# A change to a kernel

A Trainium2 kernel in raw Bass. Each change is traced through the code before it is run; then its result is given, and at the end why.

## The inputs

From the reference program:

~~~python
kernel_name = 'mk_adj_preln_d2_adj_r2_984c3d'
~~~

The reference program's inputs, by name, type and shape:

~~~text
x: float32 [32, 256, 128]
adj: float32 [256, 256]
L0_gnn_W1: float32 [256, 128]
L0_gnn_b1: float32 [256]
L0_gnn_g1: float32 [256]
L0_gnn_be1: float32 [256]
L0_gnn_W2: float32 [128, 256]
L0_gnn_b2: float32 [128]
L0_gnn_g2: float32 [128]
L0_gnn_be2: float32 [128]
L1_gnn_Wg0: float32 [128, 128]
L1_gnn_bg0: float32 [128]
L1_gnn_Wg1: float32 [128, 128]
L1_gnn_bg1: float32 [128]
L1_gnn_Wih: float32 [4, 512, 128]
L1_gnn_Whh: float32 [4, 512, 128]
L1_gnn_bih: float32 [4, 512]
L1_gnn_bhh: float32 [4, 512]
~~~

## The kernel

This version passes the check below. Parts that the changes do not touch are left out, as marked.

~~~python
import concourse.bass as bass
from concourse import mybir
from contextlib import ExitStack
F32 = mybir.dt.float32
F32R = mybir.dt.float32r
ALU = mybir.AluOpType
ACT = mybir.ActivationFunctionType
AX = mybir.AxisListType
P = 128
KIB = 1024
def gnn_lstm_kernel(nc, x, adj, W1, b1, g1, be1, W2, b2, g2, be2,
                    Wg0, bg0, Wg1, bg1, Wih, Whh, bih, bhh, out):
    B, N, D = x.shape
    TT = N // P
    HH = W1.shape[0] // P
    GB = 4
    NG = B // GB
    GC = GB * N
    BANK = 512
    CHUNKS = NG // 2
    CB = 2 * GB
    SKIP = Wih.shape[0]
    GATES = Wih.shape[1] // P
    RG = TT * GB
    EPS = 1e-5
    R_B1, R_G1, R_BE1 = 0, HH, 2 * HH
    R_B2, R_G2, R_BE2 = 3 * HH, 3 * HH + 1, 3 * HH + 2
    R_BIH = 3 * HH + 3
    R_BHH = R_BIH + SKIP * GATES
    ROWS = R_BHH + SKIP * GATES
    ctx = ExitStack()
    with ctx:
        base = -(-nc.sbuf_base // 64) * 64
        def row_bytes(shape):
            n = 4
            for d in shape[1:]:
                n *= d
            return n
        def at(name, shape, dt, offset):
            return nc.alloc_sbuf_tensor_at(name, shape, dt, offset=base + offset)
        NMAT = 2 * SKIP - 1
        HALF = NG // 2
        AT_X, AT_Z, AT_Z2, AT_WL, AT_Y, AT_S, AT_R, AT_SMALL = (
            k * KIB for k in (0, 32, 96, 128, 156, 164, 180, 196))
        x_row = at("x_row", [P, TT, B, D], F32, AT_X)
        z1 = at("z1", [P, HH, NG, GC], F32, AT_Z)
        h_hi = at("h_hi", [P, NG, GC], F32R, AT_Z)
        h_lo = at("h_lo", [P, NG, GC], F32R, AT_Z + 32 * KIB)
# ... lines 49 to 59 left out
        raw_bg = at("raw_bg", [P, 2, D], F32, AT_Z2 + 30 * KIB)
        raw_v = at("raw_v", [ROWS, D], F32, AT_Z2 + 31 * KIB)
        normed2 = at("normed2", [P, 2, TT, GB, D], F32, AT_Z2)
        w1_hi = at("w1_hi", [P, HH, P], F32R, AT_Z2 + 22 * KIB)
        w1_lo = at("w1_lo", [P, HH, P], F32R, AT_Z2 + 23 * KIB)
        adj_t = at("adj_t", [P, TT, N], F32, AT_Z2 + 24 * KIB)
        mid_hi = at("mid_hi", [P, HALF, BANK], F32R, AT_Z2)
        mid_lo = at("mid_lo", [P, HALF, BANK], F32R, AT_Z2 + 8 * KIB)
        cell = at("cell", [P, HALF, BANK], F32, AT_Z2 + 16 * KIB)
        o_row = at("o_row", [P, 2, TT, GB, D], F32, AT_Z2 + 24 * KIB)
        wl_hi = at("wl_hi", [P, NMAT, GATES, P], F32R, AT_WL)
        wl_lo = at("wl_lo", [P, NMAT, GATES, P], F32R, AT_WL + NMAT * 2 * KIB)
        normed = at("normed", [P, 2, TT, GB, D], F32, AT_Y)
        y_col = at("y_col", [P, 2, GC], F32, AT_Y)
        s_hi = at("s_hi", [P, 2, GC], F32R, AT_S)
        s_lo = at("s_lo", [P, 2, GC], F32R, AT_S + 8 * KIB)
        r_hi = at("r_hi", [P, 2, GC], F32R, AT_R)
        r_lo = at("r_lo", [P, 2, GC], F32R, AT_R + 8 * KIB)
        h_sum = at("h_sum", [P, 2, GC], F32, AT_R + 8 * KIB)
        gate = at("gate", [P, HALF, GATES, BANK], F32, AT_Y)
        st1 = at("st1", [P, HH, 2 * NG, 6], F32, AT_R + 15 * KIB)
        st2 = at("st2", [P, 2 * NG, 6], F32, AT_Y)
        w2_t = at("w2_t", [P, HH, P], F32, AT_R + 14 * KIB)
        raw_a = at("raw_a", [P, TT, N], F32, AT_Z + 48 * KIB)
        a_norm = at("a_norm", [P, TT, N], F32, AT_Z + 50 * KIB)
# ... lines 85 to 90 left out
        def sb(name, shape, dt=F32):
            t = at(name, shape, dt, small["at"])
            small["at"] += -(-row_bytes(shape) // 32) * 32
            return t
# ... lines 95 to 116 left out
        ps = ctx.enter_context(nc.psum_tensor("ps", [P, 8, BANK], F32))
        def both(first):
            return ps[:, first:first + 2, :].rearrange("p a c -> p (a c)")
        def sem(name):
            return ctx.enter_context(nc.semaphore(name))
        ld_adj, ld_w1, ld_w, ld_vec, ld_bg, ld_lstm = (sem(n) for n in ("ld_adj", "ld_w1", "ld_w", "ld_vec", "ld_bg", "ld_lstm"))
        LOADS = [(0, GB), (GB, GB)] + [(c * CB, CB) for c in range(1, CHUNKS)]
# ... lines 124 to 131 left out
        wl_ps, wl_head, wl_done = sem("wl_ps"), sem("wl_head"), sem("wl_done")
# ... lines 133 to 141 left out
        y_ready, y_ps, x1_ready = sem("y_ready"), sem("y_ps"), sem("x1_ready")
        n_ready, n_head, n_tail = sem("n_ready"), sem("n_head"), sem("n_tail")
        agg2_ps, agg2_head, agg2_tail = (sem(n) for n in ("agg2_ps", "agg2_head", "agg2_tail"))
        r_ps, r_head, r_tail = sem("r_ps"), sem("r_head"), sem("r_tail")
        u_ps, u_head, u_tail = sem("u_ps"), sem("u_head"), sem("u_tail")
        h_ps, h_head, h_tail = sem("h_ps"), sem("h_head"), sem("h_tail")
        gates_ps = sem("gates_ps")
        ig_ready, f_ready, o_ready = sem("ig_ready"), sem("f_ready"), sem("o_ready")
        c_ready, tc_ready, h_done = sem("c_ready"), sem("tc_ready"), sem("h_done")
        sum_ready = sem("sum_ready")
        out_ps, row_ready = sem("out_ps"), sem("row_ready")
        out_done = [sem(f"out_done{k}") for k in range(2)]
        def act_tiles(g):
            return RG // 2 if g < 2 else RG // 4
        LN_ROWS = [(first // CB, slice(first % CB // GB * RG, (first % CB + graphs) // GB * RG)) for first, graphs in LOADS]
        STEPS = []
        for w in range(1, SKIP + 1):
            count = N // w
# ... lines 160 to 163 left out
        LAST = len(STEPS) - 1
        BEHIND = (0, 0, 0, 0)
        TURN = (0, 1, 2, 3)
        ROWS_AFTER, ROWS_APART = 5, 2
# ... lines 168 to 181 left out
        AT_END = [g for g, _ in due]
        ORDER += [(g, None) for g in AT_END]
        assert [g for g, n in ORDER if n is None] == list(range(NG))
        UNIT = {}
        for g, n in ORDER:
            if n is not None:
                UNIT[g, n] = len(UNIT)
        def row_banks(g):
            if g in AT_END:
                first = 2 * (AT_END.index(g) % 4)
                return first, first + 1
            return 1, 5
        POOL_SUMS = NG - 2
        def slot_done(g, n):
            if n:
                return UNIT[g, n - 1] + 1
            return UNIT[g - HALF, LAST] + 1 if g >= HALF else 0
        def seq(t, g, w, s, first, count):
            v = t[:, g, :].rearrange("p (t b) -> p t b", b=GB)
            lo = first * w + s
            return v[:, lo:lo + (count - 1) * w + 1:w, :]
        block = ctx.enter_context(nc.Block())
        @block.sync
        def _(sp):
            def load_x(n):
                first, graphs = LOADS[n]
                for t in range(TT):
                    sp.dma_start(x_row[:, t, first:first + graphs, :],
                                 x[first:first + graphs, t * P:(t + 1) * P, :].rearrange("b p d -> p b d")
                                 ).then_inc(ld_x[n], 16)
            sp.dma_start(raw_a[:, :, :], adj.rearrange("(t p) m -> p t m", p=P)).then_inc(ld_adj, 16)
            load_x(0)
            load_x(1)
            sp.dma_start(raw_1[:, :, :], W1.rearrange("(k p) d -> p k d", p=P)).then_inc(ld_w1, 16)
            for n in range(2, len(LOADS)):
                load_x(n)
            for n in range(len(LOADS)):
                sp.wait_ge(ld_x[n], 16 * TT)
                sp.sem_inc(x_landed, 1)
            sp.dma_start(raw_2[:, :], W2).then_inc(ld_w, 16)
            sp.dma_start(raw_g[:, 0, :], Wg0).then_inc(ld_w, 16)
            sp.dma_start(raw_g[:, 1, :], Wg1).then_inc(ld_w, 16)
            for w in range(SKIP):
                sp.dma_start(raw_l[:, w, :, :], Wih[w].rearrange("(q p) d -> p q d", p=P)).then_inc(ld_lstm, 16)
            for w in range(1, SKIP):
                sp.dma_start(raw_l[:, SKIP + w - 1, :, :], Whh[w].rearrange("(q p) d -> p q d", p=P)).then_inc(ld_lstm, 16)
            sp.wait_ge(const_ready, 5)
            for q in (0, 32, 64):
                for layer, v in ((0, bg0), (1, bg1)):
                    sp.dma_start(raw_bg[q:q + 1, layer, :], v.rearrange("(k p) -> k p", p=P)).then_inc(ld_bg, 16)
            for k in range(2):
                sp.sem_inc(out_done[k], 16 * TT)
            with sp.Fori(0, CHUNKS) as i:
                for k in range(2):
                    sp.wait_ge(row_ready, 2 * i + k + 1)
                    for t in range(TT):
                        sp.dma_start(out[bass.ds(i * CB + k * GB, GB), t * P:(t + 1) * P, :].rearrange("b p d -> p b d"),
                                     o_row[:, k, t, :, :]).then_inc(out_done[k], 16)
            for k in range(2):
                sp.wait_ge(out_done[k], 16 * TT * (CHUNKS + 1))
        @block.gpsimd
        def _(pool):
            pool.memset(ident[:, :], 0.0).then_inc(const_ready, 1)
            pool.wait_ge(const_ready, 1)
            pool.affine_select(out=ident[:, :], in_=ident[:, :], compare_op=ALU.not_equal, fill=1.0,
                               base=0, pattern=[[-1, P]], channel_multiplier=1).then_inc(const_ready, 1)
            pool.memset(raw_bg[:, :, :], 0.0).then_inc(const_ready, 1)
            pool.memset(ones[:, :], 1.0).then_inc(const_ready, 1)
            pool.memset(rs_rows[:, :].bitcast(F32), 0.0).then_inc(const_ready, 1)
            pool.memset(powers[:, :], -0.5).then_inc(const_ready, 1)
            pool.wait_ge(const_ready, 6)
            links = {"value": 0}
            def link(instruction):
                links["value"] = links["value"] + 1
                instruction.then_inc(pstep, 1)
                pool.wait_ge(pstep, links["value"])
            def root(n, dst, v):
                pool.wait_ge(var_ready, n + 1)
                pool.tensor_tensor(dst, v, powers[:, 0:v.shape[-1]], ALU.pow).then_inc(root_ready, 1)
            def layernorm_stats(n, stats, temps, rstd_, shift_):
                even, odd = stats[:, :, 1], stats[:, :, 4]
                mean2, diff, both_, sq, v4, less_mean2 = temps
                half_r = both_
                pool.wait_ge(st_ready, n + 1)
                pool.tensor_tensor(mean2, even, odd, ALU.add)
                pool.tensor_tensor(diff, even, odd, ALU.subtract)
                link(pool.tensor_tensor(both_, stats[:, :, 2], stats[:, :, 5], ALU.add))
                pool.tensor_tensor(sq, diff, diff, ALU.mult)
                pool.tensor_scalar(less_mean2, mean2, -1.0, None, ALU.mult)
                link(pool.tensor_scalar(v4, both_, 4.0 / D, 4.0 * EPS, ALU.mult, ALU.add))
                link(pool.tensor_tensor(v4, v4, sq, ALU.add))
                link(pool.tensor_tensor(half_r, v4, powers[:, 0:v4.shape[-1]], ALU.pow))
                pool.tensor_tensor(shift_, less_mean2, half_r, ALU.mult)
                pool.tensor_scalar(rstd_, half_r, 2.0, None, ALU.mult).then_inc(stat_ready, 1)
                pool.wait_ge(stat_ready, n + 1)
            def normalise(dst, n, g, rstd_, shift_):
                k = g % 2
                if g >= 2:
                    pool.wait_ge(n_head, n - 1)
                    pool.wait_ge(n_tail, n - 1)
                for m in range(RG - act_tiles(g)):
                    t, b = divmod(m, GB)
                    last = pool.tensor_scalar(dst[:, k, t, b, :], x_row[:, t, g * GB + b, :],
                                              rstd_[:, m:m + 1], shift_[:, m:m + 1], ALU.mult, ALU.add)
                last.then_inc(n_ready, 1)
            root(0, deg[:, 4, :], deg[:, 3, :])
            for n, (first, graphs) in enumerate(LOADS):
# ... lines 289 to 291 left out
                for g in range(first // GB, (first + graphs) // GB):
                    rows = slice(g % 2 * RG, (g % 2 + 1) * RG)
                    normalise(normed, g, g, rstd1[:, c, rows], shift1[:, c, rows])
            root(1, bnt[:, 1, 0:HH], bnt[:, 0, 0:HH])
            root(2, bnt[:, 1, 0:1], bnt[:, 0, 0:1])
            for g in range(NG):
                k = g % 2
                layernorm_stats(len(LOADS) + g, lnst[:, k, :, :], [lnt[:, k, t, :] for t in range(6)], rstd[:, k, :], shift[:, k, :])
                normalise(normed2, NG + g, g, rstd[:, k, :], shift[:, k, :])
            for g in range(POOL_SUMS):
                pool.wait_ge(h_done, UNIT[g, LAST] + 1)
                if g >= 2:
                    pool.wait_ge(out_ps, g - 1)
                pool.tensor_tensor(h_sum[:, g % 2, :], h_hi[:, g, :].bitcast(F32), h_lo[:, g, :].bitcast(F32),
                                   ALU.add).then_inc(sum_ready, 1)
        @block.tensor
        def _(pe):
            def three(dst, w_hi, w_lo, m_hi, m_lo, start, stop):
                pe.matmul(dst, w_hi, m_hi, start=start, stop=False, skip_group_check=True)
                pe.matmul(dst, w_hi, m_lo, start=False, stop=False, skip_group_check=True)
                return pe.matmul(dst, w_lo, m_hi, start=False, stop=stop, skip_group_check=True)
            def aggregate(k, a_hi, a_lo, done):
                for b in range(GB):
                    for m in range(TT):
                        rows = slice((m * GB + b) * D, (m * GB + b + 1) * D)
                        last = three(ps[:, 2 * k + b // 2, (b % 2) * N:(b % 2 + 1) * N], s_hi[:, k, rows], s_lo[:, k, rows],
                                     a_hi[:, m, :], a_lo[:, m, :], m == 0 and b % 2 == 0, m == TT - 1)
                last.then_inc(done, 1)
# ... lines 320 to 351 left out
            pe.wait_ge(ld_vec, 16 * 8)
            pe.wait_ge(z1_sb, 2 + 2 * NG)
            pe.transpose(ps[:, 5, 0:ROWS], raw_v[:, :], ident[0:ROWS, 0:ROWS]).then_inc(setup_ps, 1)
            pe.wait_ge(ld_w, 48)
# ... lines 356 to 361 left out
            def transpose_lstm(first, count):
                for n in range(first, first + count):
                    for q in range(GATES):
                        last = pe.transpose(ps[:, n % 4, q * P:(q + 1) * P], raw_l[:, n, q, :], ident[:, :])
                    last.then_inc(wl_ps, 1)
            pe.wait_ge(ld_lstm, 16 * NMAT)
            transpose_lstm(0, 4)
            pe.wait_ge(setup_sb, 4)
            pe.wait_ge(rs_read, 1)
            with pe.Fori(0, CHUNKS) as i:
                for k in range(2):
# ... lines 373 to 376 left out
                            last = pe.matmul(ps[:, 4 + 2 * k + c, :], w2_t[:, hh, :],
                                             z1[:, hh, 2 * i + k, c * BANK:(c + 1) * BANK],
                                             start=hh == 0, stop=hh == HH - 1)
                    last.then_inc(z2_ps, 1)
            pe.wait_ge(wl_done, 4)
            transpose_lstm(4, NMAT - 4)
            def rows_again(k):
                for t in range(TT):
                    for b in range(GB):
                        last = pe.transpose(ps[:, 4 + 2 * k + t, b * D:(b + 1) * D],
                                            y_col[:, k, b * N + t * P:b * N + (t + 1) * P], ident[:, :])
                last.then_inc(y_ps, 1)
            for k in range(2):
                pe.wait_ge(y_ready, k + 1)
                rows_again(k)
            def graph_layers(i, more):
                for k in range(2):
                    pe.wait_ge(n_tail, NG + 2 * i + k + 1)
                    aggregate(k, adj_hi, adj_lo, agg2_ps)
                    if more:
                        pe.wait_ge(y_ready, 2 * i + 2 + k + 1)
                        pe.wait_ge(h_tail, 2 * i + k + 1)
                        rows_again(k)
                for k in range(2):
                    pe.wait_ge(agg2_tail, 2 * i + k + 1)
                    for c in range(2):
                        dst = ps[:, 2 * k + c, :]
                        for n in range(2):
                            pe.matmul(dst[:, n * N:(n + 1) * N], bg_r[:, 0, :], rs_rows[:, :], start=n == 0, stop=False,
                                      skip_group_check=True)
                        cols = slice(c * BANK, (c + 1) * BANK)
                        last = three(dst, wg_hi[:, 0, :], wg_lo[:, 0, :], s_hi[:, k, cols], s_lo[:, k, cols], False, True)
                    last.then_inc(r_ps, 1)
                for k in range(2):
                    pe.wait_ge(r_tail, 2 * i + k + 1)
                    if more:
                        pe.wait_ge(x1_ready, 2 * i + 2 + k + 1)
                    else:
                        pe.wait_ge(h_tail, 2 * i + k + 1)
                    for n in range(GB * TT):
                        cols = slice(n * P, (n + 1) * P)
                        dst = ps[:, 4 + 2 * k + n // 4, (n % 4) * P:(n % 4 + 1) * P]
                        pe.matmul(dst, r_hi[:, k, cols], wg_hi[:, 1, :], start=True, stop=False, skip_group_check=True)
                        pe.matmul(dst, r_hi[:, k, cols], wg_lo[:, 1, :], start=False, stop=False, skip_group_check=True)
                        last = pe.matmul(dst, r_lo[:, k, cols], wg_hi[:, 1, :], start=False, stop=True, skip_group_check=True)
                    last.then_inc(u_ps, 1)
                for k in range(2):
                    pe.wait_ge(u_tail, 2 * i + k + 1)
                    for c in range(2):
                        for n in range(2):
                            pe.matmul(ps[:, 4 + 2 * k + c, n * N:(n + 1) * N], bg_r[:, 1, :], rs_rows[:, :],
                                      start=n == 0, stop=False, skip_group_check=True)
                    for b in range(GB):
                        for m in range(TT):
                            cols = slice(b * N + m * P, b * N + (m + 1) * P)
                            last = three(ps[:, 4 + 2 * k + b // 2, (b % 2) * N:(b % 2 + 1) * N],
                                         s_hi[:, k, cols], s_lo[:, k, cols],
                                         adj_hi[:, m, :], adj_lo[:, m, :], False, m == TT - 1)
                    last.then_inc(h_ps, 1)
            with pe.Fori(0, CHUNKS - 1) as i:
                graph_layers(i, True)
            graph_layers(CHUNKS - 1, False)
            def unit(k, g, n):
                w, s, first, count = STEPS[n]
                cols, q = count * GB, g % HALF
                x_hi, x_lo = (seq(t, g, w, s, first, count) for t in (h_hi, h_lo))
                gates = (0, 2, 1, 3) if s else (0, 2, 3)
                if s == 0 and w > 1:
                    pe.wait_ge(h_done, slot_done(g, n))
                for f in gates:
                    last = three(ps[:, 4 * k + f, 0:cols], wl_hi[:, w - 1, f, :], wl_lo[:, w - 1, f, :],
                                 x_hi, x_lo, True, s == 0)
                if s:
                    pe.wait_ge(h_done, slot_done(g, n))
                    m_hi, m_lo = mid_hi[:, q, 0:cols], mid_lo[:, q, 0:cols]
                    for f in gates:
                        last = three(ps[:, 4 * k + f, 0:cols], wl_hi[:, SKIP + w - 2, f, :],
                                     wl_lo[:, SKIP + w - 2, f, :], m_hi, m_lo, False, True)
                last.then_inc(gates_ps, 1)
            def rows_out(g):
                pe.wait_ge(sum_ready, g + 1)
                v = h_sum[:, g % 2, :].rearrange("p (t b) -> p b t", b=GB)
                for t in range(TT):
                    for b in range(GB):
                        last = pe.transpose(ps[:, row_banks(g)[t], b * D:(b + 1) * D], v[:, b, t * P:(t + 1) * P], ident[:, :])
                last.then_inc(out_ps, 1)
            pe.wait_ge(h_tail, 2 + NG)
            held = {}
            for g, n in ORDER:
                if n is None:
                    banks_ = row_banks(g)
                else:
                    k = UNIT[g, n] % 2
                    banks_ = [4 * k + f for f in ((0, 1, 2, 3) if STEPS[n][1] else (0, 2, 3))]
                units_read = max((held[bank][0] for bank in banks_ if bank in held), default=0)
                rows_read = max((held[bank][1] for bank in banks_ if bank in held), default=0)
                if units_read:
                    pe.wait_ge(o_ready, units_read)
                if rows_read:
                    pe.wait_ge(row_ready, rows_read)
                if n is None:
                    rows_out(g)
                else:
                    unit(k, g, n)
                for bank in banks_:
                    unit_, rows_ = held.get(bank, (0, 0))
                    held[bank] = (unit_, g + 1) if n is None else (UNIT[g, n] + 1, rows_)
        @block.scalar
        def _(act):
# ... lines 486 to 492 left out
            def normalise(dst, n, i, k, rstd_, shift_, tiles):
                for m in range(RG - tiles, RG):
                    t, b = divmod(m, GB)
                    last = act.activation(dst[:, k, t, b, :], x_row[:, t, i * CB + (k * GB + b), :], ACT.Identity,
                                          bias=shift_[:, m:m + 1], scale=rstd_[:, m:m + 1])
                last.then_inc(n_act, 1)
                act.wait_ge(n_act, n + 1)
            def normalise_1(i, k, tiles):
                n = 2 * i + k
                rows = slice(k * RG, (k + 1) * RG)
                normalise(normed, n, i, k, rstd1[:, i, rows], shift1[:, i, rows], tiles)
            def normalise_2(i, k, tiles):
                n = 2 * i + k
                act.wait_ge(stat_ready, len(LOADS) + n + 1)
                normalise(normed2, NG + n, i, k, rstd[:, k, :], shift[:, k, :], tiles)
            def rows_head(src, n, k):
                act.wait_ge(n_ready, n + 1)
                act.activation(s_hi[:, k, :], src[:, k, :, :, :].rearrange("p t b d -> p (t b d)"),
                               ACT.Relu).then_inc(n_head, 1)
            for k in range(2):
                act.wait_ge(stat_ready, k + 1)
                normalise_1(0, k, act_tiles(k))
                rows_head(normed, k, k)
            def first_half(i, more):
                def hidden(k, hh):
                    act.wait_ge(z1_ps, 2 * (2 * i + k) + hh + 1)
                    act.activation(z1[:, hh, 2 * i + k, :], both(4 + 2 * hh), ACT.Copy).then_inc(z1_sb, 1)
                def next_tiles(k):
                    act.wait_ge(stat_ready, i + 3)
                    act.wait_ge(n_tail, 2 * i + k + 1)
                    normalise_1(i + 1, k, act_tiles(2))
# ... lines 524 to 539 left out
            first_half(CHUNKS - 1, False)
            def lstm_head(n, bank):
                act.wait_ge(wl_ps, n + 1)
                act.activation(wl_hi[:, n, :, :].rearrange("p q c -> p (q c)"), bank, ACT.Copy).then_inc(wl_head, 1)
            act.wait_ge(bn1_ready, 1)
            with act.Fori(0, CHUNKS) as i:
# ... lines 546 to 550 left out
                lstm_head(i, ps[:, i, :])
            for n in range(4, NMAT):
                lstm_head(n, ps[:, n % 4, :])
            act.wait_ge(bn2_ready, 1)
            def batchnormed(i, k):
                act.activation(y_col[:, k, :], z2[:, 2 * i + k, :], ACT.Identity,
                               bias=sh_a[:, 2:3], scale=sc_a[:, 2:3]).then_inc(y_ready, 1)
            def graph_layers(i, more):
                if more:
                    for k in range(2):
                        act.wait_ge(y_ps, 2 * i + k + 1)
                        batchnormed(i + 1, k)
                for k in range(2):
                    act.wait_ge(agg2_ps, 2 * i + k + 1)
                    act.activation(s_hi[:, k, :], both(2 * k), ACT.Copy).then_inc(agg2_head, 1)
                for k in range(2):
                    act.wait_ge(r_ps, 2 * i + k + 1)
                    act.activation(r_hi[:, k, :], both(2 * k), ACT.Relu).then_inc(r_head, 1)
                for k in range(2):
                    act.wait_ge(u_ps, 2 * i + k + 1)
                    act.activation(s_hi[:, k, :], both(4 + 2 * k), ACT.Copy).then_inc(u_head, 1)
                for k in range(2):
                    if more:
                        normalise_2(i + 1, k, act_tiles(2))
                    act.wait_ge(h_ps, 2 * i + k + 1)
                    if more:
                        rows_head(normed2, NG + 2 * i + 2 + k, k)
                    act.activation(h_hi[:, 2 * i + k, :].rearrange("p (t b) -> p t b", b=GB),
                                   both(4 + 2 * k).rearrange("p (b t) -> p t b", b=GB), ACT.Relu).then_inc(h_head, 1)
            for k in range(2):
                batchnormed(0, k)
            for k in range(2):
                normalise_2(0, k, act_tiles(k))
                rows_head(normed2, NG + k, k)
            with act.Fori(0, CHUNKS - 1) as i:
                graph_layers(i, True)
            graph_layers(CHUNKS - 1, False)
            def tanh_c(u, q, cols):
                act.wait_ge(c_ready, u + 1)
                act.activation(gate[:, q, 2, 0:cols], cell[:, q, 0:cols], ACT.Tanh).then_inc(tc_ready, 1)
            before = None
            for g, n in ORDER:
                if n is None:
# ... lines 594 to 599 left out
                for f in (0, 2, 1, 3) if s else (0, 2, 3):
                    if f == 0:
                        act.wait_ge(gates_ps, u + 1)
                        if slot_done(g, n):
                            act.wait_ge(h_done, slot_done(g, n))
                    col = (w - 1) * GATES + f
                    last = act.activation(gate[:, q, f, 0:cols], ps[:, 4 * (u % 2) + f, 0:cols],
# ... lines 607 to 617 left out
        def _(dve):
# ... lines 619 to 621 left out
            def link(instruction):
                links["value"] = links["value"] + 1
                instruction.then_inc(step, 1)
                dve.wait_ge(step, links["value"])
            def split(head, tail, src):
                link(dve.tensor_copy(head, src))
                return dve.tensor_tensor(tail, src, head.bitcast(F32), ALU.subtract)
            def rows_tail(src, n, k):
                dve.wait_ge(n_head, n + 1)
                dve.scalar_tensor_tensor(out=s_lo[:, k, :], in0=src[:, k, :, :, :].rearrange("p t b d -> p (t b d)"),
                                         scalar=0.0, in1=s_hi[:, k, :].bitcast(F32), op0=ALU.max,
                                         op1=ALU.subtract).then_inc(n_tail, 1)
            def row_stats(i, k):
                for t in range(TT):
                    for b in range(GB):
                        last = dve.bn_stats(lnst[:, k, t * GB + b, :], x_row[:, t, i * CB + (k * GB + b), :])
                last.then_inc(st_ready, 1)
            def batchnorm_affine(n, stats, first, width, rows, done):
                for k, s in enumerate(stats):
                    last = dve.bn_aggr(mv[:, first + k, :], s)
                link(last)
                mean, var = mv[:, first:first + width, 0], mv[:, first:first + width, 1]
                v, root, mu, d = (bnt[:, t, 0:width] for t in range(4))
                scale, shift_ = sc_a[:, first:first + width], sh_a[:, first:first + width]
                dve.tensor_scalar(v, var, EPS, None, ALU.add).then_inc(var_ready, 1)
                if n == 1:
                    dve.wait_ge(setup_ps, 4)
                    link(dve.tensor_copy(vec[:, :], ps[:, 5, 0:ROWS]))
                bias, gamma, beta = (vec[:, r:r + width] for r in rows)
                link(dve.tensor_tensor(mu, mean, bias, ALU.add))
                link(dve.tensor_tensor(d, bias, mu, ALU.subtract))
                dve.wait_ge(root_ready, n + 1)
                link(dve.tensor_tensor(scale, root, gamma, ALU.mult))
                link(dve.tensor_tensor(d, d, scale, ALU.mult))
                dve.tensor_tensor(shift_, d, beta, ALU.add).then_inc(done, 1)
            row, col, diag, total, dinv = (deg[:, k, :] for k in range(5))
            dve.wait_ge(const_ready, 5)
# ... lines 659 to 681 left out
            def load_stats(n, c, first, graphs):
                dve.wait_ge(x_landed, n)
                for b in range(first, first + graphs):
                    for t in range(TT):
                        m = (b // GB * TT + t) * GB + b % GB
                        last = dve.bn_stats(lnst1[:, c, m, :], x_row[:, t, c * CB + b, :])
                return last
# ... lines 689 to 697 left out
            rows_tail(normed, 0, 0)
            load_stats(3, 1, 0, CB).then_inc(st_ready, 1)
            rows_tail(normed, 1, 1)
            load_stats(4, 2, 0, CB).then_inc(st_ready, 1)
            def first_half(i, more, stats_too):
                def hidden_stats(k, hh):
                    dve.wait_ge(z1_sb, 2 + 2 * (2 * i + k) + hh + 1)
                    for c in range(2):
                        dve.bn_stats(st1[:, hh, 2 * (2 * i + k) + c, :],
                                     z1[:, hh, 2 * i + k, c * BANK:(c + 1) * BANK]).then_inc(step, 1)
# ... lines 708 to 711 left out
                if stats_too:
                    load_stats(len(LOADS), CHUNKS - 1, 0, CB).then_inc(st_ready, 1)
                if more:
                    rows_tail(normed, 2 * i + 2, 0)
# ... lines 716 to 743 left out
            split(wg_hi[:, :, :], wg_lo[:, :, :], raw_g[:, :, :])
            def lstm_tail(n, bank):
                dve.wait_ge(wl_head, n + 1)
                dve.tensor_tensor(wl_lo[:, n, :, :].rearrange("p q c -> p (q c)"), bank,
                                  wl_hi[:, n, :, :].rearrange("p q c -> p (q c)").bitcast(F32),
                                  ALU.subtract).then_inc(wl_done, 1)
            with dve.Fori(0, CHUNKS) as i:
                for k in range(2):
# ... lines 752 to 757 left out
                    if k == 0:
                        lstm_tail(i, ps[:, i, :])
            links["value"] = links["value"] + NG * 2
            dve.wait_ge(step, links["value"])
            batchnorm_affine(2, [st2[:, :, :]], HH, 1, (R_B2, R_G2, R_BE2), bn2_ready)
            for n in range(4, NMAT):
                lstm_tail(n, ps[:, n % 4, :])
            def add_rows(i, k):
                dve.wait_ge(y_ps, 2 * i + k + 1)
                g4 = x_row[:, :, bass.ds(i * CB + k * GB, GB), :]
                dve.tensor_tensor(g4, ps[:, 4 + 2 * k:6 + 2 * k, :].rearrange("p t (b d) -> p t b d", b=GB), g4,
                                  ALU.add).then_inc(x1_ready, 1)
            def graph_layers(i, more):
                for k in range(2):
                    if more and k:
                        dve.wait_ge(x1_ready, 2 * i + 2 + k)
                    dve.wait_ge(agg2_head, 2 * i + k + 1)
                    dve.tensor_tensor(s_lo[:, k, :], both(2 * k), s_hi[:, k, :].bitcast(F32),
                                      ALU.subtract).then_inc(agg2_tail, 1)
                    if more and k:
                        row_stats(i + 1, 0)
                    if more and k == 0:
                        add_rows(i + 1, 0)
                for k in range(2):
                    if more and k:
                        dve.wait_ge(x1_ready, 2 * i + 4)
                    dve.wait_ge(r_head, 2 * i + k + 1)
                    dve.scalar_tensor_tensor(out=r_lo[:, k, :], in0=both(2 * k), scalar=0.0,
                                             in1=r_hi[:, k, :].bitcast(F32), op0=ALU.max,
                                             op1=ALU.subtract).then_inc(r_tail, 1)
                    if more and k == 0:
                        add_rows(i + 1, 1)
                if more:
                    row_stats(i + 1, 1)
                for k in range(2):
                    dve.wait_ge(u_head, 2 * i + k + 1)
                    dve.tensor_tensor(s_lo[:, k, :], both(4 + 2 * k), s_hi[:, k, :].bitcast(F32),
                                      ALU.subtract).then_inc(u_tail, 1)
                for k in range(2):
                    if more:
                        rows_tail(normed2, NG + 2 * i + 2 + k, k)
                    dve.wait_ge(h_head, 2 * i + k + 1)
                    head = h_hi[:, 2 * i + k, :].rearrange("p (t b) -> p t b", b=GB)
                    dve.scalar_tensor_tensor(out=h_lo[:, 2 * i + k, :].rearrange("p (t b) -> p t b", b=GB),
                                             in0=both(4 + 2 * k).rearrange("p (b t) -> p t b", b=GB), scalar=0.0,
                                             in1=head.bitcast(F32), op0=ALU.max, op1=ALU.subtract).then_inc(h_tail, 1)
            for k in range(2):
                add_rows(0, k)
                dve.wait_ge(x1_ready, k + 1)
                row_stats(0, k)
            for k in range(2):
                rows_tail(normed2, NG + k, k)
            with dve.Fori(0, CHUNKS - 1) as i:
                graph_layers(i, True)
            graph_layers(CHUNKS - 1, False)
            def count(instruction):
                links["value"] = links["value"] + 1
                instruction.then_inc(step, 1)
                return links["value"]
            def h_product(g, n):
                o_, tc_ = (gate[:, g % HALF, f, 0:STEPS[n][3] * GB] for f in (3, 2))
                dve.wait_ge(tc_ready, UNIT[g, n] + 1)
                return count(dve.tensor_tensor(o_, o_, tc_, ALU.mult))
            def h_parts(g, n):
                w, s, first, windows = STEPS[n]
                q = g % HALF
                h_ = gate[:, q, 3, 0:windows * GB]
                if s < w - 1:
                    return mid_hi[:, q, 0:windows * GB], mid_lo[:, q, 0:windows * GB], h_
                hi, lo = (seq(t, g, w, s, first, windows) for t in (h_hi, h_lo))
                return hi, lo, h_.rearrange("p (t b) -> p t b", b=GB)
            def finish(g, n):
                h_there = h_product(g, n)
                hi, lo, h_ = h_parts(g, n)
                dve.wait_ge(step, h_there)
                head_there = count(dve.tensor_copy(hi, h_))
                dve.wait_ge(step, head_there)
                dve.tensor_tensor(lo, h_, hi.bitcast(F32), ALU.subtract).then_inc(h_done, 1)
            def add_result(g):
                dve.wait_ge(out_ps, g + 1)
                dve.wait_ge(out_done[g % 2], (g // 2 + 1) * 16 * TT)
                for t, bank in enumerate(row_banks(g)):
                    last = dve.tensor_tensor(o_row[:, g % 2, t, :, :], ps[:, bank, :].rearrange("p (b d) -> p b d", b=GB),
                                             x_row[:, t, g * GB:(g + 1) * GB, :], ALU.add)
                last.then_inc(row_ready, 1)
            before = None
            forgets = 0
            for g, n in ORDER:
                if n is None:
                    if before and g in AT_END:
                        finish(*before)
                        before = None
                    if g >= POOL_SUMS:
                        dve.wait_ge(h_done, UNIT[g, LAST] + 1)
                        dve.wait_ge(out_ps, g - 1)
                        dve.tensor_tensor(h_sum[:, g % 2, :], h_hi[:, g, :].bitcast(F32), h_lo[:, g, :].bitcast(F32),
                                          ALU.add).then_inc(sum_ready, 1)
                    add_result(g)
                    continue
                w, s, first, windows = STEPS[n]
                q, cols, u = g % HALF, windows * GB, UNIT[g, n]
                if before and slot_done(g, n) == u:
                    finish(*before)
                    before = None
# ... lines 862 to 878 left out
                if s:
                    dve.wait_ge(step, kept_there)
                    dve.tensor_tensor(c_, i_, f_, ALU.add).then_inc(c_ready, 1)
                if before:
                    dve.wait_ge(step, head_there)
                    dve.tensor_tensor(lo, h_, hi.bitcast(F32), ALU.subtract).then_inc(h_done, 1)
                before = (g, n)
            if before:
                finish(*before)
_INS = ['x', 'adj', 'L0_gnn_W1', 'L0_gnn_b1', 'L0_gnn_g1', 'L0_gnn_be1', 'L0_gnn_W2', 'L0_gnn_b2', 'L0_gnn_g2',
        'L0_gnn_be2', 'L1_gnn_Wg0', 'L1_gnn_bg0', 'L1_gnn_Wg1', 'L1_gnn_bg1', 'L1_gnn_Wih', 'L1_gnn_Whh',
        'L1_gnn_bih', 'L1_gnn_bhh']
def kernel(**inputs):
# ... lines 892 to 897 left out
    for name in _INS:
        a = _np.ascontiguousarray(inputs[name])
        arrays[f"in_{name}_dram"] = a
        args.append(nc.dram_tensor(f"in_{name}_dram", a.shape, _mybir.dt.from_np(a.dtype), kind="ExternalInput").ap())
    shape = arrays["in_x_dram"].shape
    args.append(nc.dram_tensor("out_0_dram", shape, _mybir.dt.from_np(_np.dtype("float32")), kind="ExternalOutput").ap())
# ... lines 904 to 907 left out
~~~

## The check

Each version is built for the chip and then run in the instruction-level simulator with its race detector on. The run must end, and the outputs must be finite and agree with the reference within bounds. A version can fail by a data race, a semaphore race, a deadlock, NaN or inf, wrong values, a read of memory that it has not written, or a refusal by the build. The simulator fills memory that was never written with NaN and refuses most reads of bytes that still belong to an earlier tile. The race detector takes semaphore waits and drains, with what follows from them, as order. Queue order serves between TensorE's matmuls and transposes, except in the row-tile case below; on another engine it does not order a compute instruction's write after an earlier compute instruction's read, whatever the distance. It also counts as data races, when nothing orders them, two engines on one PSUM bank and 32-partition quadrant, reads included; two matmuls from different row tiles of one tiling mode into one bank and quadrant; and two Pool instructions in which different Q7 cores both read or both write the same 16 partitions, the cores being counted from each operand's start partition. A wait on an engine's compute instruction covers its earlier compute instructions. Most reads of SBUF or PSUM bytes last written under another tensor's name are refused, padding included.

## Change 1, to the kernel above

~~~diff
--- before.py
+++ after.py
@@ -66,7 +66,7 @@
         mid_hi = at("mid_hi", [P, HALF, BANK], F32R, AT_Z2)
         mid_lo = at("mid_lo", [P, HALF, BANK], F32R, AT_Z2 + 8 * KIB)
         cell = at("cell", [P, HALF, BANK], F32, AT_Z2 + 16 * KIB)
-        o_row = at("o_row", [P, 2, TT, GB, D], F32, AT_Z2 + 24 * KIB)
+        h_sum = at("h_sum", [P, 2, GC], F32, AT_Z2 + 24 * KIB)
         wl_hi = at("wl_hi", [P, NMAT, GATES, P], F32R, AT_WL)
         wl_lo = at("wl_lo", [P, NMAT, GATES, P], F32R, AT_WL + NMAT * 2 * KIB)
         normed = at("normed", [P, 2, TT, GB, D], F32, AT_Y)
@@ -75,7 +75,6 @@
         s_lo = at("s_lo", [P, 2, GC], F32R, AT_S + 8 * KIB)
         r_hi = at("r_hi", [P, 2, GC], F32R, AT_R)
         r_lo = at("r_lo", [P, 2, GC], F32R, AT_R + 8 * KIB)
-        h_sum = at("h_sum", [P, 2, GC], F32, AT_R + 8 * KIB)
         gate = at("gate", [P, HALF, GATES, BANK], F32, AT_Y)
         st1 = at("st1", [P, HH, 2 * NG, 6], F32, AT_R + 15 * KIB)
         st2 = at("st2", [P, 2 * NG, 6], F32, AT_Y)
@@ -148,9 +147,9 @@
         gates_ps = sem("gates_ps")
         ig_ready, f_ready, o_ready = sem("ig_ready"), sem("f_ready"), sem("o_ready")
         c_ready, tc_ready, h_done = sem("c_ready"), sem("tc_ready"), sem("h_done")
-        sum_ready = sem("sum_ready")
+        sum_ready, last_sum_ready = sem("sum_ready"), sem("last_sum_ready")
         out_ps, row_ready = sem("out_ps"), sem("row_ready")
-        out_done = [sem(f"out_done{k}") for k in range(2)]
+        out_done = sem("out_done")
         def act_tiles(g):
             return RG // 2 if g < 2 else RG // 4
         LN_ROWS = [(first // CB, slice(first % CB // GB * RG, (first % CB + graphs) // GB * RG)) for first, graphs in LOADS]
@@ -191,7 +190,8 @@
                 first = 2 * (AT_END.index(g) % 4)
                 return first, first + 1
             return 1, 5
-        POOL_SUMS = NG - 2
+        LAST_G = NG - 1
+        SUMS = 2
         def slot_done(g, n):
             if n:
                 return UNIT[g, n - 1] + 1
@@ -229,16 +229,12 @@
             for q in (0, 32, 64):
                 for layer, v in ((0, bg0), (1, bg1)):
                     sp.dma_start(raw_bg[q:q + 1, layer, :], v.rearrange("(k p) -> k p", p=P)).then_inc(ld_bg, 16)
-            for k in range(2):
-                sp.sem_inc(out_done[k], 16 * TT)
-            with sp.Fori(0, CHUNKS) as i:
-                for k in range(2):
-                    sp.wait_ge(row_ready, 2 * i + k + 1)
-                    for t in range(TT):
-                        sp.dma_start(out[bass.ds(i * CB + k * GB, GB), t * P:(t + 1) * P, :].rearrange("b p d -> p b d"),
-                                     o_row[:, k, t, :, :]).then_inc(out_done[k], 16)
-            for k in range(2):
-                sp.wait_ge(out_done[k], 16 * TT * (CHUNKS + 1))
+            with sp.Fori(0, NG) as g:
+                for t in range(TT):
+                    sp.wait_ge(row_ready, g * TT + (t + 1))
+                    sp.dma_start(out[bass.ds(g * GB, GB), t * P:(t + 1) * P, :].rearrange("b p d -> p b d"),
+                                 x_row[:, t, bass.ds(g * GB, GB), :]).then_inc(out_done, 16)
+            sp.wait_ge(out_done, 16 * TT * NG)
         @block.gpsimd
         def _(pool):
             pool.memset(ident[:, :], 0.0).then_inc(const_ready, 1)
@@ -298,11 +294,11 @@
                 k = g % 2
                 layernorm_stats(len(LOADS) + g, lnst[:, k, :, :], [lnt[:, k, t, :] for t in range(6)], rstd[:, k, :], shift[:, k, :])
                 normalise(normed2, NG + g, g, rstd[:, k, :], shift[:, k, :])
-            for g in range(POOL_SUMS):
+            for g in range(LAST_G):
                 pool.wait_ge(h_done, UNIT[g, LAST] + 1)
-                if g >= 2:
-                    pool.wait_ge(out_ps, g - 1)
-                pool.tensor_tensor(h_sum[:, g % 2, :], h_hi[:, g, :].bitcast(F32), h_lo[:, g, :].bitcast(F32),
+                if g >= SUMS:
+                    pool.wait_ge(out_ps, g - SUMS + 1)
+                pool.tensor_tensor(h_sum[:, g % SUMS, :], h_hi[:, g, :].bitcast(F32), h_lo[:, g, :].bitcast(F32),
                                    ALU.add).then_inc(sum_ready, 1)
         @block.tensor
         def _(pe):
@@ -380,23 +376,27 @@
                     last.then_inc(z2_ps, 1)
             pe.wait_ge(wl_done, 4)
             transpose_lstm(4, NMAT - 4)
-            def rows_again(k):
+            def rows_again(k, bank):
                 for t in range(TT):
                     for b in range(GB):
-                        last = pe.transpose(ps[:, 4 + 2 * k + t, b * D:(b + 1) * D],
+                        last = pe.transpose(ps[:, bank + t, b * D:(b + 1) * D],
                                             y_col[:, k, b * N + t * P:b * N + (t + 1) * P], ident[:, :])
                 last.then_inc(y_ps, 1)
-            for k in range(2):
-                pe.wait_ge(y_ready, k + 1)
-                rows_again(k)
-            def graph_layers(i, more):
+            for n in range(4):
+                pe.wait_ge(y_ready, n + 1)
+                rows_again(n % 2, (4 + 2 * n) % 8)
+            pe.wait_ge(x1_ready, 4)
+            def graph_layers(i, rows_too):
+                def rows_ahead(k):
+                    if rows_too:
+                        pe.wait_ge(y_ready, 2 * i + 4 + k + 1)
+                        pe.wait_ge(h_tail, 2 * i + k + 1)
+                        rows_again(k, 4 + 2 * k)
                 for k in range(2):
                     pe.wait_ge(n_tail, NG + 2 * i + k + 1)
                     aggregate(k, adj_hi, adj_lo, agg2_ps)
-                    if more:
-                        pe.wait_ge(y_ready, 2 * i + 2 + k + 1)
-                        pe.wait_ge(h_tail, 2 * i + k + 1)
-                        rows_again(k)
+                    if k == 0:
+                        rows_ahead(0)
                 for k in range(2):
                     pe.wait_ge(agg2_tail, 2 * i + k + 1)
                     for c in range(2):
@@ -407,10 +407,12 @@
                         cols = slice(c * BANK, (c + 1) * BANK)
                         last = three(dst, wg_hi[:, 0, :], wg_lo[:, 0, :], s_hi[:, k, cols], s_lo[:, k, cols], False, True)
                     last.then_inc(r_ps, 1)
+                    if k == 0:
+                        rows_ahead(1)
                 for k in range(2):
                     pe.wait_ge(r_tail, 2 * i + k + 1)
-                    if more:
-                        pe.wait_ge(x1_ready, 2 * i + 2 + k + 1)
+                    if rows_too:
+                        pe.wait_ge(x1_ready, 2 * i + 4 + k + 1)
                     else:
                         pe.wait_ge(h_tail, 2 * i + k + 1)
                     for n in range(GB * TT):
@@ -433,9 +435,10 @@
                                          s_hi[:, k, cols], s_lo[:, k, cols],
                                          adj_hi[:, m, :], adj_lo[:, m, :], False, m == TT - 1)
                     last.then_inc(h_ps, 1)
-            with pe.Fori(0, CHUNKS - 1) as i:
+            with pe.Fori(0, CHUNKS - 2) as i:
                 graph_layers(i, True)
-            graph_layers(CHUNKS - 1, False)
+            for i in range(CHUNKS - 2, CHUNKS):
+                graph_layers(i, False)
             def unit(k, g, n):
                 w, s, first, count = STEPS[n]
                 cols, q = count * GB, g % HALF
@@ -454,8 +457,11 @@
                                      wl_lo[:, SKIP + w - 2, f, :], m_hi, m_lo, False, True)
                 last.then_inc(gates_ps, 1)
             def rows_out(g):
-                pe.wait_ge(sum_ready, g + 1)
-                v = h_sum[:, g % 2, :].rearrange("p (t b) -> p b t", b=GB)
+                if g == LAST_G:
+                    pe.wait_ge(last_sum_ready, 1)
+                else:
+                    pe.wait_ge(sum_ready, g + 1)
+                v = h_sum[:, g % SUMS, :].rearrange("p (t b) -> p b t", b=GB)
                 for t in range(TT):
                     for b in range(GB):
                         last = pe.transpose(ps[:, row_banks(g)[t], b * D:(b + 1) * D], v[:, b, t * P:(t + 1) * P], ident[:, :])
@@ -473,7 +479,7 @@
                 if units_read:
                     pe.wait_ge(o_ready, units_read)
                 if rows_read:
-                    pe.wait_ge(row_ready, rows_read)
+                    pe.wait_ge(row_ready, TT * rows_read)
                 if n is None:
                     rows_out(g)
                 else:
@@ -555,11 +561,11 @@
             def batchnormed(i, k):
                 act.activation(y_col[:, k, :], z2[:, 2 * i + k, :], ACT.Identity,
                                bias=sh_a[:, 2:3], scale=sc_a[:, 2:3]).then_inc(y_ready, 1)
-            def graph_layers(i, more):
-                if more:
+            def graph_layers(i, more, rows_too):
+                if rows_too:
                     for k in range(2):
-                        act.wait_ge(y_ps, 2 * i + k + 1)
-                        batchnormed(i + 1, k)
+                        act.wait_ge(y_ps, 2 * i + 2 + k + 1)
+                        batchnormed(i + 2, k)
                 for k in range(2):
                     act.wait_ge(agg2_ps, 2 * i + k + 1)
                     act.activation(s_hi[:, k, :], both(2 * k), ACT.Copy).then_inc(agg2_head, 1)
@@ -580,11 +586,15 @@
             for k in range(2):
                 batchnormed(0, k)
             for k in range(2):
+                act.wait_ge(y_ps, k + 1)
+                batchnormed(1, k)
+            for k in range(2):
                 normalise_2(0, k, act_tiles(k))
                 rows_head(normed2, NG + k, k)
-            with act.Fori(0, CHUNKS - 1) as i:
-                graph_layers(i, True)
-            graph_layers(CHUNKS - 1, False)
+            with act.Fori(0, CHUNKS - 2) as i:
+                graph_layers(i, True, True)
+            graph_layers(CHUNKS - 2, True, False)
+            graph_layers(CHUNKS - 1, False, False)
             def tanh_c(u, q, cols):
                 act.wait_ge(c_ready, u + 1)
                 act.activation(gate[:, q, 2, 0:cols], cell[:, q, 0:cols], ACT.Tanh).then_inc(tc_ready, 1)
@@ -762,31 +772,27 @@
             batchnorm_affine(2, [st2[:, :, :]], HH, 1, (R_B2, R_G2, R_BE2), bn2_ready)
             for n in range(4, NMAT):
                 lstm_tail(n, ps[:, n % 4, :])
-            def add_rows(i, k):
+            def add_rows(i, k, bank):
                 dve.wait_ge(y_ps, 2 * i + k + 1)
                 g4 = x_row[:, :, bass.ds(i * CB + k * GB, GB), :]
-                dve.tensor_tensor(g4, ps[:, 4 + 2 * k:6 + 2 * k, :].rearrange("p t (b d) -> p t b d", b=GB), g4,
+                dve.tensor_tensor(g4, ps[:, bank:bank + 2, :].rearrange("p t (b d) -> p t b d", b=GB), g4,
                                   ALU.add).then_inc(x1_ready, 1)
-            def graph_layers(i, more):
-                for k in range(2):
-                    if more and k:
-                        dve.wait_ge(x1_ready, 2 * i + 2 + k)
+            def graph_layers(i, more, rows_too):
+                for k in range(2):
                     dve.wait_ge(agg2_head, 2 * i + k + 1)
                     dve.tensor_tensor(s_lo[:, k, :], both(2 * k), s_hi[:, k, :].bitcast(F32),
                                       ALU.subtract).then_inc(agg2_tail, 1)
-                    if more and k:
+                    if more and k == 0:
                         row_stats(i + 1, 0)
-                    if more and k == 0:
-                        add_rows(i + 1, 0)
-                for k in range(2):
-                    if more and k:
-                        dve.wait_ge(x1_ready, 2 * i + 4)
+                    if rows_too and k == 0:
+                        add_rows(i + 2, 0, 4)
+                for k in range(2):
                     dve.wait_ge(r_head, 2 * i + k + 1)
                     dve.scalar_tensor_tensor(out=r_lo[:, k, :], in0=both(2 * k), scalar=0.0,
                                              in1=r_hi[:, k, :].bitcast(F32), op0=ALU.max,
                                              op1=ALU.subtract).then_inc(r_tail, 1)
-                    if more and k == 0:
-                        add_rows(i + 1, 1)
+                    if rows_too and k == 0:
+                        add_rows(i + 2, 1, 6)
                 if more:
                     row_stats(i + 1, 1)
                 for k in range(2):
@@ -802,14 +808,18 @@
                                              in0=both(4 + 2 * k).rearrange("p (b t) -> p t b", b=GB), scalar=0.0,
                                              in1=head.bitcast(F32), op0=ALU.max, op1=ALU.subtract).then_inc(h_tail, 1)
             for k in range(2):
-                add_rows(0, k)
+                add_rows(0, k, 4 + 2 * k)
                 dve.wait_ge(x1_ready, k + 1)
                 row_stats(0, k)
             for k in range(2):
+                add_rows(1, k, 2 * k)
+            dve.wait_ge(x1_ready, 4)
+            for k in range(2):
                 rows_tail(normed2, NG + k, k)
-            with dve.Fori(0, CHUNKS - 1) as i:
-                graph_layers(i, True)
-            graph_layers(CHUNKS - 1, False)
+            with dve.Fori(0, CHUNKS - 2) as i:
+                graph_layers(i, True, True)
+            graph_layers(CHUNKS - 2, True, False)
+            graph_layers(CHUNKS - 1, False, False)
             def count(instruction):
                 links["value"] = links["value"] + 1
                 instruction.then_inc(step, 1)
@@ -835,11 +845,10 @@
                 dve.tensor_tensor(lo, h_, hi.bitcast(F32), ALU.subtract).then_inc(h_done, 1)
             def add_result(g):
                 dve.wait_ge(out_ps, g + 1)
-                dve.wait_ge(out_done[g % 2], (g // 2 + 1) * 16 * TT)
                 for t, bank in enumerate(row_banks(g)):
-                    last = dve.tensor_tensor(o_row[:, g % 2, t, :, :], ps[:, bank, :].rearrange("p (b d) -> p b d", b=GB),
-                                             x_row[:, t, g * GB:(g + 1) * GB, :], ALU.add)
-                last.then_inc(row_ready, 1)
+                    rows = x_row[:, t, g * GB:(g + 1) * GB, :]
+                    dve.tensor_tensor(rows, ps[:, bank, :].rearrange("p (b d) -> p b d", b=GB), rows,
+                                      ALU.add).then_inc(row_ready, 1)
             before = None
             forgets = 0
             for g, n in ORDER:
@@ -847,11 +856,10 @@
                     if before and g in AT_END:
                         finish(*before)
                         before = None
-                    if g >= POOL_SUMS:
-                        dve.wait_ge(h_done, UNIT[g, LAST] + 1)
-                        dve.wait_ge(out_ps, g - 1)
-                        dve.tensor_tensor(h_sum[:, g % 2, :], h_hi[:, g, :].bitcast(F32), h_lo[:, g, :].bitcast(F32),
-                                          ALU.add).then_inc(sum_ready, 1)
+                        dve.wait_ge(h_done, UNIT[LAST_G, LAST] + 1)
+                        dve.wait_ge(out_ps, LAST_G - SUMS + 1)
+                        dve.tensor_tensor(h_sum[:, LAST_G % SUMS, :], h_hi[:, LAST_G, :].bitcast(F32),
+                                          h_lo[:, LAST_G, :].bitcast(F32), ALU.add).then_inc(last_sum_ready, 1)
                     add_result(g)
                     continue
                 w, s, first, windows = STEPS[n]
~~~

### Trace

**1. The diff in order.**
- Layout: `o_row` goes. `h_sum` (8 KiB) moves to `AT_Z2 + 24 * KIB`.
- Semaphores: `last_sum_ready` is new, and `out_done` becomes one semaphore instead of two.
- Constants: `LAST_G = NG - 1`, `SUMS = 2`.
- SP: one loop over NG stores `x_row` directly, with a `row_ready` wait per half.
- Pool: sums graphs 0 to NG-2.
- PE: `rows_again(k, bank)`. Four rounds run up front, on banks 4, 6, 0, 2, then a wait for `x1_ready` 4. Inside the loop the rows run two chunks ahead.
- PE: `rows_out` waits on `last_sum_ready` for the last graph. The held-bank wait is scaled by TT.
- ACT: `batchnormed(1, k)` comes up front, `i + 2` in the loop.
- DVE: `add_rows(i, k, bank)`, moved `row_stats`, last sum on DVE, `add_result` in place in `x_row`.

**2. Sizes.** `AT_Y - AT_WL` is 28 KiB, and `wl_hi` plus `wl_lo` take NMAT * 4 KiB, so NMAT = 7 and SKIP = 4. The 32 KiB `x_row` fits TT = 2, B = 32, D = 128, so NG = 8, CHUNKS = 4, HALF = 4, GC = 1024.

**3. `h_sum` placement.** It covers `AT_Z2` + 24 to 32 KiB. `cell` ends at +24 KiB and `wl_hi` begins at +32 KiB. Earlier tenants among the printed names are `adj_t`, `raw_bg` and `raw_v`, all of the setup. Pool's first write follows `pool.wait_ge(h_done, UNIT[0, LAST] + 1)`, an LSTM result that depends on PE, ACT and DVE work after the setup. PE reads only what was written as `h_sum`. No fault here.

**4. Output path.** `add_result(g)` adds PSUM to `rows` and writes `rows`, the same bytes in the same order, with one PSUM input. It increments `row_ready` twice per graph. SP at g = 0 waits 1, 2; at g = 4 waits 9, 10; at g = 7 waits 15, 16. The DVE total is 16. The final wait is 16 * 2 * 8 = 256, the full sum of 16 DMAs, so partial increments from several DMAs cannot satisfy it early. Nothing rewrites a stored slice. The PE wait `TT * rows_read` matches two increments per graph.

**5. Could the last sum deadlock?** The DVE lines now sit under `if before and g in AT_END`, so they run once, at the first end graph, after `finish(*before)`. They wait for `out_ps` >= 7 - 2 + 1 = 6. The construction of `due` is left out. If AT_END is 4, 5, 6, 7, `rows_out(4)` and `rows_out(5)` must run before DVE adds either. Their banks are 0,1 and 2,3; only bank 1 was held by earlier rows, whose additions precede on DVE. Pool's sums for 4 and 5 wait for `out_ps` 3 and 4. So 6 is reached. Slot 7 % 2 = 1 was last read by `rows_out(5)`, which is what `out_ps` 6 says. On this assumption the path closes.

**6. y_col in the prologue.** ACT makes `batchnormed(0, 0)` and `(0, 1)` (`y_ready` 1, 2), then waits `y_ps` k + 1 before rewriting slot k (`y_ready` 3, 4). PE waits `y_ready` n + 1. DVE reads banks 4, 6, 0, 2 in the same sequence with `y_ps` 1 to 4. Indices and counts agree.

**7. Who last used banks 0 to 3 before PE rounds n = 2 and 3?** Just before the four rounds stands `transpose_lstm(4, NMAT - 4)`, matrices 4, 5, 6 into `ps[:, n % 4, ...]`, banks 0, 1, 2. Two engines read those banks: ACT in `lstm_head(n, ps[:, n % 4, :])` and DVE in `lstm_tail(n, ps[:, n % 4, :])`, the latter incrementing `wl_done` to 5, 6, 7. PE's only wait on that semaphore is `pe.wait_ge(wl_done, 4)`, before the transposes, which covers tails 0 to 3.

Round n = 2 writes banks 0 and 1, after `pe.wait_ge(y_ready, 3)`. Does that wait carry the DVE tails? `y_ready` 3 comes from ACT's `batchnormed(1, 0)`. ACT's earlier instructions include heads 4 to 6, so the ACT reads are covered. For DVE, ACT's latest acquisition is `act.wait_ge(bn2_ready, 1)`. On DVE, `batchnorm_affine(2, ..., bn2_ready)` is issued before `for n in range(4, NMAT): lstm_tail(...)`. So `bn2_ready` covers nothing of tails 4, 5, 6. The remaining ACT wait, `act.wait_ge(y_ps, k + 1)`, names PE itself.

**8. Is there any other path from the tails to PE?** DVE's first later signal is `x1_ready` from `add_rows(0, 0, 4)`. PE waits `x1_ready` 4 only after all four rounds. `n_tail` comes later still. Before the change the first PE write to bank 0 after the tails was `aggregate(0)`, behind `pe.wait_ge(n_tail, NG + 1)`, which DVE raises after the tails; rounds on banks 4 to 7 did not touch these banks. That protection now comes after the new writes.

So PE's transposes into bank 0 (n = 2, t = 0) and bank 1 (t = 1) are unordered with DVE's reads in `lstm_tail(4)` and `lstm_tail(5)`, and those into bank 2 (n = 3) with `lstm_tail(6)`. Both sides span all 128 partitions, hence the same bank and quadrants. The Trainium skill's PSUM page says the hardware does not arbitrate such an access and that PSUM must be guarded by semaphores per bank and quadrant. If PE came first, `wl_lo` would also be computed from the wrong rows; with ordinary timing the tails are likely done by then, but no semaphore says so.

**9. Remaining places.** In the loop, `rows_ahead(0)` waits `h_tail` 2i + 1, which frees banks 4, 5. `rows_ahead(1)` waits 2i + 2, for banks 6, 7. The u matmuls wait `x1_ready` 2i + 5 and 2i + 6; with four up front, i = 0 gives 5 and 6, matching `add_rows(2, k)`. At i = 1 these are 7 and 8, the total. The tail trips i = 2, 3 use `h_tail` instead. `row_stats(1, 0)` reads rows behind `dve.wait_ge(x1_ready, 4)`. At i = 1 it reads chunk 2, written on DVE one trip earlier; PE's `x1_ready` wait leads to `u_ps`, `u_head` and on to DVE, so that is ordered.

**10. Weighing.** The unordered pair in steps 7 and 8 holds on every schedule, since order is taken from semaphore waits and none connects tails 4 to 6 with the PE writes. It comes before the LSTM and output changes, which otherwise appear sound. The forecast is a data race on PSUM banks 0 to 2 between PE's `rows_again` rounds 2 and 3 and DVE's `lstm_tail`.

Verdict before the run: it fails with a data race (chance of passing: 5 in 100).

### Result

The version failed with a data race.

~~~text
PsumBankConflict: PSUM bank conflict (core 0): PE WRITE(ps) and the earlier DVE READ(ps) both use PSUM bank 0, partitions 0-31, and nothing orders them: the earlier instruction is DVE instruction #192 and engine PE is only synchronized with DVE instructions through #191.
Prior Instruction I-4778 : DVE TensorTensor wait:S[wl_head]>=5 out=[dt.float32r@wl_lo_75_set+2048:[[3584, 128], [1, 512]]] in=[dt.float32@ps_set:[[4096, 128], [1, 512]], dt.float32@wl_hi_74_set+2048:[[3584, 128], [1, 512]]] op=AluOpType.subtract  update:S[wl_done]++1
Current Instruction I-814 :  PE Matmult wait:S[y_ready]>=3 out=[dt.float32@ps_set:[[4096, 128], [1, 128]]] in=[dt.float32@ident_93_set:[[128, 128], [1, 128]], dt.float32@y_col_77_set:[[2048, 128], [1, 128]]] start_tensor_calc=True stop_tensor_calc=True is_transpose=True tile_size=(128, 128) tile_position=(0, 0) 
~~~

## Trying a fix

Steps 7 and 8 already found it. DVE #192, waiting `wl_head` 5, is `lstm_tail(4)` reading bank 0; PE's write behind `y_ready` 3 is round n = 2. A repair must order all three late tails before rounds 2 and 3: `wl_done` NMAT does so without delaying rounds 0 and 1.

~~~diff
--- before.py
+++ after.py
@@ -385,4 +385,6 @@
             for n in range(4):
                 pe.wait_ge(y_ready, n + 1)
+                if n == 2:
+                    pe.wait_ge(wl_done, NMAT)
                 rows_again(n % 2, (4 + 2 * n) % 8)
             pe.wait_ge(x1_ready, 4)
~~~

`lstm_tail` increments `wl_done` four times in its loop and three times after it, so NMAT = 7 is the exact total and covers the reads of banks 0, 1 and 2. Those tails need only heads and transposes issued before the four rounds, so the wait should not deadlock. The remaining risk is a fault this one hid, in the rows two chunks ahead or the last sum, whose order rests partly on left-out lines; the printed counts agree. Chance of passing: 86 in 100.

The patched version passed the check.

The pass confirms that this wait closes the reported race and that no deadlock or second fault that the check sees was hidden behind it; the patched version was not run on a chip. It cures the fault. It gives up the overlap of round n = 2 with `lstm_tail(6)`, since that round writes banks 0 and 1 only; waits for 6 at n = 2 and 7 at n = 3 would also serve. "Those tails need only heads and transposes" omits `batchnorm_affine(2, ...)`, which stands before them on DVE and waits for Pool's `root_ready` 3.

## Why change 1 failed

The rule, from the check and the Trainium skill's PSUM page: two engines' accesses to one bank and quadrant need an order between them, which semaphore waits give, directly or through another engine. In the passing kernel the early rounds used banks 4 to 7, and `aggregate(0, ...)` came behind `n_tail`, raised after the tails. A chip has the same missing order: an overlap raises `PSUM_COLLISION`, and a late tail would read the new rows. Whether the two would overlap in time on a chip was not tested.

The trace in hindsight. Steps 7 and 8 decided it, and both hold. The recounts hold as well: NMAT 7, 256 for `out_done`, `x1_ready` 5 to 8 in the loop, `out_ps` 6.

Step 5 assumed AT_END, whose construction is left out. The patched version changes nothing there, so its pass settles in the simulator the doubts of steps 3 to 6 and 9: `h_sum`'s place, the output counts, the last sum and the chunk lookahead. The message stops at bank 0; the races on banks 1 and 2 follow from the code, and the wait for `wl_done` 7 covers all three.

To carry over. When PE work is moved ahead onto PSUM banks it did not use at that point, list every other engine that still reads or writes those banks in the same quadrants and find a wait that covers its last such access; a semaphore that the engine raised before that access does not.
